# Degree accumulation of the graph convolution regrouped from 128 places by 49 blocks to 64 low by 98 high indices, with a fold back to the block layout

A Trainium2 kernel in raw Bass, reviewed for correctness before it was run.

## The reference

~~~python
import numpy as np
import jax
import jax.numpy as jnp
def _softmax(x, axis=-1):
    return jax.nn.softmax(x, axis=axis)
def _gelu(x):
    return jax.nn.gelu(x, approximate=True)
def _silu(x):
    return jax.nn.silu(x)
def _sigmoid(x):
    return jax.nn.sigmoid(x)
def _layernorm(x, axis=-1, eps=1e-05):
    m = jnp.mean(x, axis=axis, keepdims=True)
    v = jnp.var(x, axis=axis, keepdims=True)
    return (x - m) / jnp.sqrt(v + eps)
def _scatter_add(tgt, idx, src, axis=0):
    return tgt.at[idx].add(src)
def _segment_sum(src, seg, n):
    return jax.ops.segment_sum(src, seg, n)
kernel_name = 'mk_gnn_ffn_d1_gnn_r8_b256ce'
def setup_inputs(seed: int=0):
    np.random.seed(seed)
    _w = jnp.asarray
    def _rec_inputs():
        import jax
        import jax.numpy as jnp
        _gk = jax.random.key(seed)
        x = -0.0002117 + 1 * jax.random.normal(jax.random.fold_in(_gk, 1), (6250, 256), jnp.float32)
        src = jax.random.randint(jax.random.fold_in(_gk, 2), (200000,), 0, 6250, jnp.int32)
        dst = jax.random.randint(jax.random.fold_in(_gk, 3), (200000,), 0, 6250, jnp.int32)
        _o = jnp.argsort(dst, stable=True)
        src = src[_o]
        dst = dst[_o]
        edge_weight = jax.random.uniform(jax.random.fold_in(_gk, 12), (200000,), jnp.float32, 0.0, 0.999999)
        return (x, src, dst, edge_weight)
    x, src, dst, edge_weight = _rec_inputs()
    def _L0_gnn_setup():
        import jax, jax.numpy as jnp
        import numpy as np
        IN_C, HID_C, LAT_C = (256, 64, 32)
        def gcn_conv(x, src, dst, ew, W, b):
            N = x.shape[0]
            deg = jax.ops.segment_sum(ew, dst, num_segments=N)
            dis = jnp.where(deg > 0, jax.lax.rsqrt(jnp.maximum(deg, 1e-12)), 0.0)
            norm = dis[src] * ew * dis[dst]
            h = x @ W
            out = jax.ops.segment_sum(norm[:, None] * h[src], dst, num_segments=N)
            return out + b
        def add_self_loops(edge_index, edge_weight, N, dtype):
            loop = jnp.arange(N, dtype=edge_index.dtype)
            src = jnp.concatenate([edge_index[0], loop])
            dst = jnp.concatenate([edge_index[1], loop])
            ew = jnp.concatenate([edge_weight, jnp.ones((N,), dtype=dtype)])
            return (src, dst, ew)
        key = jax.random.key(seed)
        ks = jax.random.split(key, 12)
        N, E = (12500, 156250)
        x = jax.random.normal(ks[0], (N, IN_C), dtype=jnp.float32)
        edge_index = jax.random.randint(ks[1], (2, E), 0, N, dtype=jnp.int64)
        edge_weight = jax.random.uniform(ks[2], (E,), dtype=jnp.float32)
        s = 0.05
        return {'x': x, 'edge_index': edge_index, 'edge_weight': edge_weight, 'W1': jax.random.normal(ks[3], (IN_C, HID_C), jnp.float32) * s, 'b1': jnp.zeros((HID_C,), jnp.float32), 'W2': jax.random.normal(ks[4], (HID_C, LAT_C), jnp.float32) * s, 'b2': jnp.zeros((LAT_C,), jnp.float32), 'Wd1': jax.random.normal(ks[5], (LAT_C, HID_C), jnp.float32) * s, 'bd1': jnp.zeros((HID_C,), jnp.float32), 'Wd2': jax.random.normal(ks[6], (HID_C, IN_C), jnp.float32) * s, 'bd2': jnp.zeros((IN_C,), jnp.float32)}
    _L0_gnn_all = _L0_gnn_setup()
    _L0_gnn_in = {k: v for k, v in _L0_gnn_all.items() if k in ('W1', 'b1', 'W2', 'b2', 'Wd1', 'bd1', 'Wd2', 'bd2')}
    del _L0_gnn_all
    def _L0_ffn_setup():
        import jax, jax.numpy as jnp
        import numpy as np
        B, S, D, F, E, K = (8, 256, 256, 1024, 8, 2)
        key = jax.random.key(seed)
        ks = jax.random.split(key, 10)
        s = 0.02
        return {'x': jax.random.normal(ks[0], (B, S, D), dtype=jnp.float32), 'Wr': jax.random.normal(ks[1], (D, E), dtype=jnp.float32) * s, 'W1s': jax.random.normal(ks[2], (D, F), dtype=jnp.float32) * s, 'b1s': jnp.zeros((F,), dtype=jnp.float32), 'W2s': jax.random.normal(ks[3], (F, D), dtype=jnp.float32) * s, 'b2s': jnp.zeros((D,), dtype=jnp.float32), 'W1p': jax.random.normal(ks[4], (E, D, F), dtype=jnp.float32) * s, 'b1p': jnp.zeros((E, F), dtype=jnp.float32), 'W2p': jax.random.normal(ks[5], (E, F, D), dtype=jnp.float32) * s, 'b2p': jnp.zeros((E, D), dtype=jnp.float32)}
    _L0_ffn_all = _L0_ffn_setup()
    _L0_ffn_in = {k: v for k, v in _L0_ffn_all.items() if k in ('Wr', 'W1s', 'b1s', 'W2s', 'b2s', 'W1p', 'b1p', 'W2p', 'b2p')}
    del _L0_ffn_all
    return {'x': x, 'src': src, 'dst': dst, 'edge_weight': edge_weight, 'L0_gnn_W1': _L0_gnn_in['W1'], 'L0_gnn_b1': _L0_gnn_in['b1'], 'L0_gnn_W2': _L0_gnn_in['W2'], 'L0_gnn_b2': _L0_gnn_in['b2'], 'L0_gnn_Wd1': _L0_gnn_in['Wd1'], 'L0_gnn_bd1': _L0_gnn_in['bd1'], 'L0_gnn_Wd2': _L0_gnn_in['Wd2'], 'L0_gnn_bd2': _L0_gnn_in['bd2'], 'L0_ffn_Wr': _L0_ffn_in['Wr'], 'L0_ffn_W1s': _L0_ffn_in['W1s'], 'L0_ffn_b1s': _L0_ffn_in['b1s'], 'L0_ffn_W2s': _L0_ffn_in['W2s'], 'L0_ffn_b2s': _L0_ffn_in['b2s'], 'L0_ffn_W1p': _L0_ffn_in['W1p'], 'L0_ffn_b1p': _L0_ffn_in['b1p'], 'L0_ffn_W2p': _L0_ffn_in['W2p'], 'L0_ffn_b2p': _L0_ffn_in['b2p']}
def reference(x, src, dst, edge_weight, L0_gnn_W1, L0_gnn_b1, L0_gnn_W2, L0_gnn_b2, L0_gnn_Wd1, L0_gnn_bd1, L0_gnn_Wd2, L0_gnn_bd2, L0_ffn_Wr, L0_ffn_W1s, L0_ffn_b1s, L0_ffn_W2s, L0_ffn_b2s, L0_ffn_W1p, L0_ffn_b1p, L0_ffn_W2p, L0_ffn_b2p):
    import jax
    import jax.numpy as jnp
    def _L0_gnn_ref(x, edge_index, edge_weight, W1, b1, W2, b2, Wd1, bd1, Wd2, bd2):
        import jax, jax.numpy as jnp
        import numpy as np
        IN_C, HID_C, LAT_C = (256, 64, 32)
        def gcn_conv(x, src, dst, ew, W, b):
            N = x.shape[0]
            deg = jax.ops.segment_sum(ew, dst, num_segments=N)
            dis = jnp.where(deg > 0, jax.lax.rsqrt(jnp.maximum(deg, 1e-12)), 0.0)
            norm = dis[src] * ew * dis[dst]
            h = x @ W
            out = jax.ops.segment_sum(norm[:, None] * h[src], dst, num_segments=N)
            return out + b
        def add_self_loops(edge_index, edge_weight, N, dtype):
            loop = jnp.arange(N, dtype=edge_index.dtype)
            src = jnp.concatenate([edge_index[0], loop])
            dst = jnp.concatenate([edge_index[1], loop])
            ew = jnp.concatenate([edge_weight, jnp.ones((N,), dtype=dtype)])
            return (src, dst, ew)
        N = x.shape[0]
        src, dst, ew = add_self_loops(edge_index, edge_weight, N, x.dtype)
        h = jax.nn.relu(gcn_conv(x, src, dst, ew, W1, b1))
        z = jax.nn.relu(gcn_conv(h, src, dst, ew, W2, b2))
        d = jax.nn.relu(z @ Wd1 + bd1)
        x_hat = jax.nn.sigmoid(d @ Wd2 + bd2)
        return x_hat
    def _L0_ffn_ref(x, Wr, W1s, b1s, W2s, b2s, W1p, b1p, W2p, b2p):
        import jax, jax.numpy as jnp
        import numpy as np
        B, S, D, F, E, K = (8, 256, 256, 1024, 8, 2)
        gelu = lambda t: jax.nn.gelu(t, approximate=False)
        shared = gelu(x @ W1s + b1s) @ W2s + b2s
        rw = jax.nn.softmax(x @ Wr, axis=-1)
        topw, topi = jax.lax.top_k(rw, K)
        topw = topw / jnp.sum(topw, axis=-1, keepdims=True)
        mask = jnp.sum(jax.nn.one_hot(topi, E, dtype=topw.dtype) * topw[..., None], axis=-2)
        h = gelu(jnp.einsum('bsd,edf->bsef', x, W1p) + b1p)
        priv = jnp.einsum('bsef,efd->bsed', h, W2p) + b2p
        routed = jnp.einsum('bsed,bse->bsd', priv, mask)
        return shared + routed
    edge_index = jnp.stack([src, dst])
    x = x + _L0_gnn_ref(_layernorm(x, axis=-1), edge_index, edge_weight, L0_gnn_W1, L0_gnn_b1, L0_gnn_W2, L0_gnn_b2, L0_gnn_Wd1, L0_gnn_bd1, L0_gnn_Wd2, L0_gnn_bd2)
    x = x + _L0_ffn_ref(_layernorm(x, axis=-1)[None], L0_ffn_Wr, L0_ffn_W1s, L0_ffn_b1s, L0_ffn_W2s, L0_ffn_b2s, L0_ffn_W1p, L0_ffn_b1p, L0_ffn_W2p, L0_ffn_b2p)[0]
    return x
_drawn_inputs = setup_inputs
def setup_inputs(seed=0):
    import zlib
    import numpy as np
    out = dict(_drawn_inputs(seed))
    spreads = {'L0_gnn_b1': (0.0, 0.8),
     'L0_gnn_b2': (0.0, 0.8),
     'L0_gnn_bd1': (0.0, 0.71),
     'L0_gnn_bd2': (0.0, 0.299),
     'L0_ffn_b1s': (0.0, 0.277),
     'L0_ffn_b2s': (0.0, 0.1),
     'L0_ffn_b1p': (0.0, 0.366),
     'L0_ffn_b2p': (0.0, 0.1)}
    factors = {'edge_weight': 8.0,
     'L0_gnn_W1': 8.0,
     'L0_gnn_W2': 8.0,
     'L0_gnn_Wd1': 8.0,
     'L0_gnn_Wd2': 5.221}
    for name, (base, spread) in spreads.items():
        noise = np.random.default_rng([zlib.crc32(name.encode()), seed]).standard_normal(out[name].shape)
        drawn = base * np.exp(spread * noise) if base else spread * noise
        out[name] = jnp.asarray(drawn.astype(out[name].dtype))
    for name, factor in factors.items():
        out[name] = (out[name] * factor).astype(out[name].dtype)
    return out
~~~

## The kernel before

This version passed the check below.

Parts that the change does not touch are left out, as marked.

~~~python
import concourse.bass as bass
from concourse import mybir
from contextlib import ExitStack
def gnn_moe_kernel(nc, x, src, dst, ew, gw1, gb1, gw2, gb2, wd1, bd1, wd2, bd2,
                   wr, w1s, b1s, w2s, b2s, w1p, b1p, w2p, b2p, out):
    f32, i32, u32 = mybir.dt.float32, mybir.dt.int32, mybir.dt.uint32
    ALU, ACT, AX = mybir.AluOpType, mybir.ActivationFunctionType, mybir.AxisListType
    P = 128
    N, D = x.shape
    E = src.shape[0]
    H, L = gw2.shape
    NE = wr.shape[1]
    F = w1s.shape[1]
    KD, KF = D // P, F // P
    NB = -(-N // P)
    NP = NB * P
    LASTB = N - (NB - 1) * P
    UC, UD = 8, 16
    UA = 5
    NTILE = -(-E // (P * 2 * UD)) * 2 * UD
    RB = -(-NTILE // P)
    NG = NTILE // UC
    assert NTILE % (2 * UC) == 0 and NTILE == 2 * UD * NB
    FULL = E // P
    REST = E - FULL * P
    TS = 7
    NT = NB // TS
    assert NB == NT * TS and NE == 8
    EPS = 1e-5
    g1_dram = nc.dram_tensor("g1_table", (NP, H), f32).ap()
    g2_dram = nc.dram_tensor("g2_table", (NP, L), f32).ap()
    span_dram = nc.dram_tensor("span_scratch", (2, RB * P // UC), i32).ap()
    UT = 2 * P
    UMAX = N * 2 // UT + NE
    x_dram = nc.dram_tensor("expert_rows", ((UMAX + 1) * UT, D), f32).ap()
    y_dram = nc.dram_tensor("expert_results", ((UMAX + 1) * UT, D), f32).ap()
    with ExitStack() as ctx:
        graph = ExitStack()
        def sb(name, shape, dt=f32):
            return ctx.enter_context(nc.sbuf_tensor(name, shape, dt))
        def sbg(name, shape, dt=f32):
            return graph.enter_context(nc.sbuf_tensor(name, shape, dt))
        def sem(name):
            return ctx.enter_context(nc.semaphore(name))
        sums = ctx.enter_context(nc.psum_tensor("psum", [P, 8 * 512], f32))
        bank = [sums[:, i * 512:(i + 1) * 512] for i in range(8)]
        xr = sb("xr", [P, NB, D])
        xT = sb("xT", [P, KD, NP])
        tri = sb("tri", [P, P])
        ones = sb("ones", [P, P])
        ident = sb("ident", [P, P])
        valid = sb("valid", [P, 1])
        mv = sb("mv", [P, NB, 2])
# ... lines 54 to 56 left out
        slots = sb("slots", [P, NB, 2])
        ends = sb("ends", [1, NE], i32)
        edges = sbg("edges", [P, 3, RB * P])
        iota = sbg("iota", [P, P])
        base = sbg("base", [P, NB])
        acc = sbg("acc", [P, NB * H])
        def acc_of(C):
            return acc[:, 0:NB * C].rearrange("p (b c) -> p b c", c=C)
        dis = sbg("dis", [P, NB])
        stat = sbg("stat", [P, NB, 6])
        tmp = sbg("tmp", [P, NB])
        half = sbg("half", [P, NB])
        spans = sbg("spans", [1, 3, NG], i32)
        nmr = sbg("nmr", [P, NB])
        xn = sbg("xn", [P, 2, D])
        dst_block, dst_place, dst_neg = (xT[:, 0, k * NTILE:(k + 1) * NTILE] for k in range(3))
        def pow_neg_half(pool, out_, in_):
            return nc.gpsimd.tensor_tensor(out_, in_, half[:, :], ALU.pow)
        with ExitStack() as c1:
            rows = [c1.enter_context(nc.sbuf_tensor(f"rows{k}", [P, RB, P], f32)) for k in range(3)]
            irow = c1.enter_context(nc.sbuf_tensor("irow", [P, RB, P], i32))
            mm = c1.enter_context(nc.sbuf_tensor("mm", [P, 2, RB], f32))
            mmg = c1.enter_context(nc.sbuf_tensor("mmg", [RB, 2, P // UC], f32))
            mmi = c1.enter_context(nc.sbuf_tensor("mmi", [RB, 2, P // UC], i32))
            q4 = c1.enter_context(nc.sbuf_tensor("q4", [1, 2, RB * P // UC], i32))
            q4f = c1.enter_context(nc.sbuf_tensor("q4f", [1, 2, NG], f32))
            nvf = c1.enter_context(nc.sbuf_tensor("nvf", [1, 2, NG], f32))
            dsti = c1.enter_context(nc.sbuf_tensor("dsti", [P, NTILE], i32))
            iotai = c1.enter_context(nc.sbuf_tensor("iotai", [P, P + NB], i32))
            zer = c1.enter_context(nc.sbuf_tensor("zer", [1, NG], f32))
            s_pad, s_src, s_dst, s_ew = sem("pad_set"), sem("src_in"), sem("dst_in"), sem("ew_in")
            s_x, s_xpad, s_conv, s_id = sem("x_in"), sem("xpad_set"), sem("rows_ready"), sem("consts_set")
            s_tp, s_ev, s_mm, s_mmt = sem("edges_transposed"), sem("edges_copied"), sem("minmax_ready"), sem("minmax_transposed")
            s_blk, s_sd, s_sl, s_ch, s_ch2, s_srcc = sem("blocks_ready"), sem("span_stored"), sem("span_loaded"), sem("vchain"), sem("pchain"), sem("src_used")
            block = c1.enter_context(nc.Block())
            RBF = FULL // P
            RR = FULL - RBF * P
# ... lines 94 to 118 left out
            def _(pool):
# ... lines 120 to 125 left out
                pool.iota(iotai[:, 0:P], pattern=[[1, P]], base=0, channel_multiplier=0)
                pool.iota(iotai[:, P:P + NB], pattern=[[P, NB]], base=0, channel_multiplier=0).then_inc(s_ch2, 1)
                pool.wait_ge(s_ch2, 1)
                pool.affine_select(out=tri[:, :], in_=tri[:, :], compare_op=ALU.is_gt, fill=0.0,
# ... lines 130 to 135 left out
            def _(v):
# ... lines 137 to 147 left out
                v.tensor_reduce(mm[:, 0, :], rows[1][:, :, :], AX.X, ALU.min)
                v.tensor_reduce(mm[:, 1, :], rows[1][:, :, :], AX.X, ALU.max).then_inc(s_mm, 1)
                v.wait_ge(s_ew, 48)
                v.wait_ge(s_src, 48)
                v.tensor_copy(rows[0][:, :, :], irow[:, :, :]).then_inc(s_conv, 1)
                v.wait_ge(s_mmt, 1)
                link(v.tensor_reduce(mmg[:, 0, :], bank[0][0:RB, 0:P].rearrange("p (g u) -> p g u", u=UC), AX.X, ALU.min))
                link(v.tensor_reduce(mmg[:, 1, :], bank[0][0:RB, P:2 * P].rearrange("p (g u) -> p g u", u=UC), AX.X, ALU.max))
                link(v.tensor_copy(mmi[:, :, :], mmg[:, :, :]))
                v.tensor_scalar(mmi[:, :, :], mmi[:, :, :], 7, None, ALU.arith_shift_right).then_inc(s_blk, 1)
                k = 0
                for b0 in range(0, RB, 4):
                    for a in range(3):
                        k += 1
                        v.wait_ge(s_tp, k)
                        w = min(4, RB - b0) * P
                        v.tensor_copy(edges[:, a, b0 * P:b0 * P + w], bank[1 + (k - 1) % 4][:, 0:w]).then_inc(s_ev, 1)
                v.wait_ge(s_sl, 16)
                link(v.tensor_copy(q4f[:, :, :], q4[:, :, 0:NG]))
                v.wait_ge(s_id, 1)
                before, more = nvf[:, 0, :], nvf[:, 1, :]
                first, last = q4f[:, 0, :], q4f[:, 1, :]
                link(v.tensor_copy(spans[:, 0, :], first))
                link(v.tensor_scalar(spans[:, 1, :], last, 1.0, None, ALU.add))
                link(v.tensor_tensor(more, last, first, ALU.subtract))
                link(v.tensor_tensor_scan(before, more, zer[:, :], 0.0, ALU.add, ALU.add))
                link(v.tensor_tensor(before, before, more, ALU.subtract))
                link(v.tensor_tensor(before, before, first, ALU.subtract))
                link(v.tensor_scalar(spans[:, 2, :], before, float(NB), None, ALU.add))
                d = edges[:, 1, 0:NTILE]
                link(v.tensor_copy(dsti[:, :], d))
                link(v.tensor_scalar(dsti[:, :], dsti[:, :], P.bit_length() - 1, None, ALU.arith_shift_right))
                link(v.tensor_copy(dst_block, dsti[:, :]))
                link(v.scalar_tensor_tensor(out=dst_place, in0=dst_block, scalar=float(-P), in1=d, op0=ALU.mult, op1=ALU.add))
                v.tensor_scalar(dst_neg, dst_place, -1.0, None, ALU.mult)
                v.wait_ge(s_x, 80)
                for t in range(NB):
                    last = v.bn_stats(stat[:, t, :], xr[:, t, :])
                link(last)
                for t in range(NB):
                    last = v.bn_aggr(mv[:, t, :], stat[:, t, :])
                link(last)
                link(v.tensor_scalar(tmp[:, :], mv[:, :, 1], EPS, None, ALU.add))
                v.tensor_copy(iota[:, :], iotai[:, 0:P])
                v.tensor_copy(base[:, :], iotai[:, P:P + NB])
            @block.tensor
            def _(pe):
                pe.wait_ge(s_id, 1)
                pe.wait_ge(s_mm, 1)
                pe.transpose(bank[0][0:RB, 0:P], mm[:, 0, :], ident[:, :])
                pe.transpose(bank[0][0:RB, P:2 * P], mm[:, 1, :], ident[:, :]).then_inc(s_mmt, 1)
                pe.wait_ge(s_conv, 1)
                k = 0
# ... lines 201 to 208 left out
        def edge_pass(name, C, table):
            U = UC
            groups = NG
            with ExitStack() as c:
                oh = [c.enter_context(nc.sbuf_tensor(f"oh{k}_{name}", [P, U, P], f32)) for k in range(3)]
                rel = c.enter_context(nc.sbuf_tensor(f"rel_{name}", [P, 3, U], f32))
                cols = c.enter_context(nc.sbuf_tensor(f"cols_{name}", [P, 2, 2, U], f32))
                idx = c.enter_context(nc.sbuf_tensor(f"idx_{name}", [P, 2, U], u32))
                msg = c.enter_context(nc.sbuf_tensor(f"msg_{name}", [P, 2, U, C], f32))
# ... lines 218 to 224 left out
                def _(act):
                    with nc.scalar.Fori(0, groups // 2) as i:
                        for s in range(2):
                            g = i * 2 + s
                            act.wait_ge(s_vec, g + 1)
                            act.activation(cols[:, s, :, :], edges[:, 1:3, bass.ds(g * U, U)], ACT.Copy).then_inc(s_cols, 1)
                            act.wait_ge(s_pe, g + 1)
                            act.activation(idx[:, s, :], edges[:, 0, bass.ds(g * U, U)], ACT.Copy).then_inc(s_idx, 1)
                @block.gpsimd
                def _(pool):
# ... lines 235 to 248 left out
                def _(v):
# ... lines 250 to 252 left out
                    def build(a, s, k, mine):
                        v.tensor_scalar(rel[:, k, :], cols[:, s, 0, :], base[:, bass.ds(a, 1)], None, ALU.subtract).then_inc(s_rel[k], 1)
                        v.wait_ge(s_rel[k], mine)
                        for j in range(U):
                            last = v.tensor_scalar(oh[k][:, j, :], iota[:, :], rel[:, k, j:j + 1], cols[:, s, 1, j:j + 1], ALU.is_equal, ALU.mult)
                        last.then_inc(s_oh[k], 1)
                    with nc.vector.Fori(0, groups // 2) as i:
                        for s in range(2):
# ... lines 261 to 265 left out
                            with nc.vector.If(end > first + 1):
                                shift = extra(v, g)
                                with nc.vector.Fori(first + 1, end) as a:
                                    v.wait_ge(s_mm[2], shift + a)
                                    build(a, s, 2, shift + a)
                                    v.wait_ge(s_oh[2], shift + a)
                            v.sem_inc(s_seen, 1)
                            v.wait_ge(s_oh[s], i + 1)
                            v.sem_inc(s_vec, 1)
                @block.tensor
                def _(pe):
# ... lines 277 to 284 left out
                    pe.sem_inc(s_mm[2], NB + 1)
                    def add(a, s, k):
                        for j in range(U):
                            last = pe.matmul(sums[:, bass.ds(a * C, C)], oh[k][:, j, :], msg[:, s, j, :], start=False, stop=True,
                                             skip_group_check=True)
                        last.then_inc(s_mm[k], 1)
                    with nc.tensor.Fori(0, groups // 2) as i:
                        for s in range(2):
# ... lines 293 to 298 left out
                            with nc.tensor.If(end > first + 1):
                                shift = extra(pe, g)
                                with nc.tensor.Fori(first + 1, end) as a:
                                    pe.wait_ge(s_oh[2], shift + a)
                                    add(a, s, 2)
                                pe.wait_ge(s_mm[2], shift + end)
                                pe.sem_inc(s_rows, 1)
                            pe.wait_ge(s_mm[s], i + 2)
                            pe.sem_inc(s_pe, 1)
        with ExitStack() as c:
# ... lines 309 to 311 left out
            def _(pool):
                pow_neg_half(pool, rstd[:, :], tmp[:, :]).then_inc(s_r, 1)
            @block.vector
            def _(v):
                v.wait_ge(s_r, 1)
                v.scalar_tensor_tensor(out=nmr[:, :], in0=mv[:, :, 0], scalar=-1.0, in1=rstd[:, :], op0=ALU.mult, op1=ALU.mult)
        def normalise(block, name, s_extra=None):
            s_n, s_t, s_e = sem(f"normed_{name}"), sem(f"transposed_{name}"), sem(f"xT_{name}")
            @block.vector
            def _(v):
                with nc.vector.Fori(0, NT) as i:
                    for j in range(TS):
                        t = i * TS + j
                        v.wait_ge(s_t, t + 1)
                        v.tensor_scalar(xn[:, 0, :], xr[:, bass.ds(t, 1), :].rearrange("p a d -> p (a d)"),
                                        mv[:, bass.ds(t, 1), 0:1].rearrange("p a b -> p (a b)"),
                                        rstd[:, bass.ds(t, 1)], ALU.subtract, ALU.mult).then_inc(s_n, 1)
            @block.tensor
            def _(pe):
# ... lines 331 to 348 left out
        def make_table(name, K, pieces, lhsT_of, w_tile, C, table):
            with ExitStack() as c:
# ... lines 351 to 353 left out
                def _(pe):
                    for t in range(NB):
                        if t >= 2:
                            pe.wait_ge(s_s, t - 1)
                        for k in range(pieces):
                            last = pe.matmul(bank[t % 2][:, 0:C], lhsT_of(k, t), w_tile[0:K, k, :], start=(k == 0), stop=(k == pieces - 1))
                        last.then_inc(s_h, 1)
                @block.vector
                def _(v):
                    for t in range(NB):
                        v.wait_ge(s_h, t + 1)
                        v.tensor_scalar(acc[:, t * C:(t + 1) * C], bank[t % 2][:, 0:C], dis[:, t:t + 1], None, ALU.mult).then_inc(s_s, 1)
                @block.sync
                def _(sp):
                    sp.wait_ge(s_s, NB)
                    sp.dma_start(table.rearrange("(b p) c -> p b c", p=P), acc_of(C)).then_inc(s_d, 16)
                    sp.wait_ge(s_d, 16)
        with ExitStack() as cg:
            w1t = cg.enter_context(nc.sbuf_tensor("gw1_sb", [P, KD, H], f32))
            w2t = cg.enter_context(nc.sbuf_tensor("gw2_sb", [H, 1, L], f32))
            b1row = cg.enter_context(nc.sbuf_tensor("gb1_sb", [P, H], f32))
            b2row = cg.enter_context(nc.sbuf_tensor("gb2_sb", [P, L], f32))
            wd1t = cg.enter_context(nc.sbuf_tensor("wd1_sb", [L, H], f32))
            wd2t = cg.enter_context(nc.sbuf_tensor("wd2_sb", [H + 1, D], f32))
            bd1c = cg.enter_context(nc.sbuf_tensor("bd1_sb", [H, 1], f32))
            with ExitStack() as c:
                s_w = sem("gnn_weights_in")
                block = c.enter_context(nc.Block())
                @block.sync
                def _(sp):
                    sp.dma_start(w1t[:, :, :], gw1.rearrange("(k p) h -> p k h", p=P)).then_inc(s_w, 16)
                    sp.dma_start(w2t[:, 0, :], gw2).then_inc(s_w, 16)
                    sp.dma_start(b1row[:, :], gb1.rearrange("(o h) -> o h", o=1).broadcast_to([P, H])).then_inc(s_w, 16)
                    sp.dma_start(b2row[:, :], gb2.rearrange("(o h) -> o h", o=1).broadcast_to([P, L])).then_inc(s_w, 16)
                    sp.dma_start(wd1t[:, :], wd1).then_inc(s_w, 16)
                    sp.dma_start(wd2t[0:H, :], wd2).then_inc(s_w, 16)
                    sp.dma_start(wd2t[H:H + 1, :], bd2.rearrange("(o h) -> o h", o=1)).then_inc(s_w, 16)
                    sp.dma_start(bd1c[:, :], bd1.rearrange("(h o) -> h o", o=1)).then_inc(s_w, 16)
                    sp.wait_ge(s_w, 128)
            with ExitStack() as c:
                UV = UD - UA
                ohp = c.enter_context(nc.sbuf_tensor("onehot_place", [P, 2, UD, P], f32))
                ohb = c.enter_context(nc.sbuf_tensor("onehot_block", [P, 2, UD, NB], f32))
                wob = c.enter_context(nc.sbuf_tensor("weighted_block", [P, 2, UD, NB], f32))
                sq = c.enter_context(nc.sbuf_tensor("square", [P, 2, UA, P], f32))
                xt = c.enter_context(nc.sbuf_tensor("xt", [P, KD, P], f32))
                s_p, s_b, s_wb, s_sq, s_pa, s_u, s_go = (sem(w) for w in (
                    "place_onehots", "block_onehots", "weighted", "squares", "place_onehots_act", "degrees_added", "weigh_started"))
                s_n, s_t, s_x, s_h, s_a = (sem(w) for w in ("row_normed", "row_transposed", "xt_ready", "h1_psum", "h1_copied"))
                block = c.enter_context(nc.Block())
                def spread(cols, u, n):
                    return cols.unsqueeze(2).broadcast_to([P, u, n])
                @block.vector
                def _(v):
                    with nc.vector.Fori(0, NB) as i:
                        for s in range(2):
                            g = i * 2 + s
                            v.wait_ge(s_u, g + 1)
                            v.tensor_tensor(ohb[:, s, :, :], iota[:, 0:NB].unsqueeze(1).broadcast_to([P, UD, NB]),
                                            spread(dst_block[:, bass.ds(g * UD, UD)], UD, NB), ALU.is_equal).then_inc(s_b, 1)
                            v.tensor_tensor(ohp[:, s, 0:UV, :], iota[:, :].unsqueeze(1).broadcast_to([P, UV, P]),
                                            spread(dst_place[:, bass.ds(g * UD, UV)], UV, P), ALU.is_equal).then_inc(s_p, 1)
                @block.gpsimd
                def _(pool):
                    with nc.gpsimd.Fori(0, NB) as i:
                        for s in range(2):
                            g = i * 2 + s
                            pool.wait_ge(s_b, g + 1)
                            pool.sem_inc(s_go, 1)
                            pool.tensor_tensor(wob[:, s, :, :], ohb[:, s, :, :], spread(edges[:, 2, bass.ds(g * UD, UD)], UD, NB),
                                               ALU.mult).then_inc(s_wb, 1)
                @block.scalar
                def _(act):
                    def copy_h(t):
                        act.wait_ge(s_h, t + 1)
                        act.activation(acc[:, bass.ds(t * H, H)], bank[1][:, 0:H], ACT.Copy).then_inc(s_a, 1)
                    def places(i, s):
                        g = i * 2 + s
                        act.wait_ge(s_u, g + 1)
                        for j in range(UA):
                            last = act.activation(sq[:, s, j, :], iota[:, :], ACT.Square, bias=dst_neg[:, bass.ds(g * UD + UV + j, 1)])
                        last.then_inc(s_sq, 1)
                        act.wait_ge(s_sq, g + 1)
                        act.activation(ohp[:, s, UV:UD, :], sq[:, s, :, :], ACT.Relu, bias=ones[:, 0:1], scale=-1.0).then_inc(s_pa, 1)
                    act.sem_inc(s_x, 1)
                    act.sem_inc(s_a, 1)
                    def normalise_row(t):
                        act.activation(xn[:, 0, :], xr[:, bass.ds(t, 1), :].rearrange("p a d -> p (a d)"), ACT.Identity,
                                       bias=nmr[:, bass.ds(t, 1)], scale=rstd[:, bass.ds(t, 1)]).then_inc(s_n, 1)
                    def copy_xt(t):
                        act.wait_ge(s_t, t + 1)
                        act.activation(xt[:, :, :], bank[0][:, 0:KD * P].rearrange("p (k c) -> p k c", k=KD), ACT.Copy).then_inc(s_x, 1)
                    normalise_row(0)
                    places(0, 0)
                    copy_xt(0)
                    places(0, 1)
                    with nc.scalar.Fori(0, NB - 1) as i:
                        normalise_row(i + 1)
                        places(i + 1, 0)
                        copy_h(i)
                        copy_xt(i + 1)
                        places(i + 1, 1)
                    copy_h(NB - 1)
                @block.tensor
                def _(pe):
                    pe.matmul(bank[7][:, 0:NB], ident[:, :], ones[:, 0:NB], start=True, stop=True).then_inc(s_go, 1)
                    pe.sem_inc(s_u, 2)
                    def degrees(i, s):
                        g = i * 2 + s
                        pe.wait_ge(s_p, g + 1)
                        pe.wait_ge(s_pa, g + 1)
                        pe.wait_ge(s_wb, g + 1)
                        for j in range(UD):
                            last = pe.matmul(bank[7][:, 0:NB], ohp[:, s, j, :], wob[:, s, j, :], start=False, stop=True, skip_group_check=True)
                        last.then_inc(s_u, 1)
                    with nc.tensor.Fori(0, NB) as i:
                        degrees(i, 0)
                        pe.wait_ge(s_n, i + 1)
                        pe.wait_ge(s_x, i + 1)
                        for k in range(KD):
                            last = pe.transpose(bank[0][:, k * P:(k + 1) * P], xn[:, 0, k * P:(k + 1) * P], ident[:, :])
                        last.then_inc(s_t, 1)
                        degrees(i, 1)
                        pe.wait_ge(s_x, i + 2)
                        pe.wait_ge(s_a, i + 1)
                        for k in range(KD):
                            last = pe.matmul(bank[1][:, 0:H], xt[:, k, :], w1t[:, k, :], start=(k == 0), stop=(k == KD - 1))
                        last.then_inc(s_h, 1)
            with ExitStack() as c:
                s_v, s_m, s_p, s_d = sem("dis_step"), sem("degree_ready"), sem("degree_root"), sem("table1_stored")
                block = c.enter_context(nc.Block())
                @block.vector
                def _(v):
                    v.tensor_scalar(tmp[:, :], bank[7][:, 0:NB], 1e-12, None, ALU.max).then_inc(s_m, 1)
                    v.tensor_scalar(dis[:, :], bank[7][:, 0:NB], 0.0, None, ALU.is_gt).then_inc(s_v, 1)
                    v.wait_ge(s_p, 1)
                    v.wait_ge(s_v, 1)
                    v.tensor_tensor(dis[:, :], dis[:, :], mv[:, :, 1], ALU.mult).then_inc(s_v, 1)
                    v.wait_ge(s_v, 2)
                    v.tensor_tensor(acc_of(H), acc_of(H), dis[:, :].unsqueeze(2).broadcast_to([P, NB, H]), ALU.mult).then_inc(s_v, 1)
                @block.gpsimd
                def _(pool):
                    pool.wait_ge(s_m, 1)
                    pow_neg_half(pool, mv[:, :, 1], tmp[:, :]).then_inc(s_p, 1)
                @block.sync
                def _(sp):
                    sp.wait_ge(s_v, 3)
                    sp.dma_start(g1_dram.rearrange("(b p) c -> p b c", p=P), acc_of(H)).then_inc(s_d, 16)
                    sp.wait_ge(s_d, 16)
            edge_pass("c1", H, g1_dram)
            hT = xT[:, 0, :]
            def finish_conv(name, C, brow):
                with ExitStack() as c:
                    s_c, s_t, s_e = sem(f"relu_{name}"), sem(f"hT_psum_{name}"), sem(f"hT_{name}")
                    block = c.enter_context(nc.Block())
                    @block.vector
                    def _(v):
                        a = acc_of(C)
                        v.tensor_tensor(a, sums[:, 0:NB * C].rearrange("p (b c) -> p b c", c=C), dis[:, :].unsqueeze(2).broadcast_to([P, NB, C]), ALU.mult).then_inc(s_c, 1)
                        v.wait_ge(s_c, 1)
                        v.tensor_tensor(a, a, brow[:, :].unsqueeze(1).broadcast_to([P, NB, C]), ALU.add).then_inc(s_c, 1)
                        v.wait_ge(s_c, 2)
                        v.tensor_scalar(a, a, 0.0, None, ALU.max).then_inc(s_c, 1)
                    @block.tensor
                    def _(pe):
                        pe.wait_ge(s_c, 3)
                        for q, t0 in enumerate(range(0, NB, 4)):
                            if q >= 2:
# ... lines 522 to 535 left out
            with ExitStack() as c:
                s_d, s_dr, s_y, s_sg, s_x1, s_st = sem("d_psum"), sem("d_relu"), sem("xhat_psum"), sem("sigmoid"), sem("x1"), sem("stats2")
                s_one, s_pw = sem("ones_row"), sem("rstd2")
                sg = c.enter_context(nc.sbuf_tensor("sg", [P, 2, D], f32))
                block = c.enter_context(nc.Block())
                dT = xT[:, 1, :]
                NQ = -(-NP // 512)
                @block.tensor
                def _(pe):
                    for q in range(NQ):
                        w = min(512, NP - q * 512)
                        if q >= 2:
                            pe.wait_ge(s_dr, q - 1)
                        pe.matmul(bank[q % 2][0:H, 0:w], wd1t[:, :], hT[0:L, q * 512:q * 512 + w], start=True, stop=True).then_inc(s_d, 1)
                    pe.wait_ge(s_one, 1)
                    pe.wait_ge(s_dr, NQ)
                    for t in range(NB):
                        if t >= 2:
                            pe.wait_ge(s_sg, t - 1)
                        pe.matmul(bank[2 + t % 2][:, 0:D], dT[0:H + 1, t * P:(t + 1) * P], wd2t[:, :], start=True, stop=True).then_inc(s_y, 1)
                @block.scalar
                def _(act):
                    for q in range(NQ):
                        w = min(512, NP - q * 512)
                        act.wait_ge(s_d, q + 1)
                        act.activation(dT[0:H, q * 512:q * 512 + w], bank[q % 2][0:H, 0:w], ACT.Relu, bias=bd1c[:, :]).then_inc(s_dr, 1)
                    for t in range(NB):
                        act.wait_ge(s_y, t + 1)
# ... lines 564 to 567 left out
                def _(v):
                    v.memset(dT[H:H + 1, :], 1.0).then_inc(s_one, 1)
                    for t in range(NB):
                        v.wait_ge(s_sg, t + 1)
                        v.tensor_tensor(xr[:, t, :], xr[:, t, :], sg[:, t % 2, :], ALU.add).then_inc(s_x1, 1)
                    v.wait_ge(s_x1, NB)
                    for t in range(NB):
# ... lines 575 to 580 left out
                    v.wait_ge(s_st, 2)
                    v.tensor_scalar(tmp[:, :], mv[:, :, 1], EPS, None, ALU.add).then_inc(s_st, 1)
                @block.gpsimd
                def _(pool):
                    pool.wait_ge(s_st, 3)
                    pow_neg_half(pool, rstd[:, :], tmp[:, :]).then_inc(s_pw, 1)
        with ExitStack() as c:
            block = c.enter_context(nc.Block())
            normalise(block, "ln2")
        graph.close()
        with ExitStack() as c:
            def sbr(name, shape, dt=f32):
                return c.enter_context(nc.sbuf_tensor(name, shape, dt))
# ... lines 594 to 620 left out
            def _(pool):
                pool.memset(zer[:, :], 0.0)
                pool.iota(ei[:, :], pattern=[[1, NE]], base=0, channel_multiplier=0).then_inc(s_i, 1)
            @block.tensor
            def _(pe):
                pe.wait_ge(s_w, 48)
                pe.transpose(bank[1][:, 0:(NE + 1) * KF], b1r[:, :], ident[0:(NE + 1) * KF, 0:(NE + 1) * KF]).then_inc(s_bt, 1)
                for t in range(NB):
                    for k in range(KD):
# ... lines 630 to 632 left out
                pe.matmul(bank[2][:, 0:NB * NE], tri[:, :], both[:, :, :].rearrange("p b e -> p (b e)"), start=True, stop=True)
                pe.matmul(bank[3][:, 0:NB * NE], ones[:, :], both[:, :, :].rearrange("p b e -> p (b e)"), start=True, stop=True).then_inc(s_cnt, 1)
            @block.scalar
            def _(act):
# ... lines 637 to 639 left out
            def _(v):
# ... lines 641 to 663 left out
                link(v.tensor_tensor(both[:, :, :], eq[:, 0, :, :], eq[:, 1, :, :], ALU.add))
                v.tensor_scalar(both[:, NB - 1, :], both[:, NB - 1, :], valid[:, :], None, ALU.mult).then_inc(s_both, 1)
                v.wait_ge(s_cnt, 1)
                count = bank[3][:, 0:NB * NE].rearrange("p (b e) -> p b e", e=NE)
# ... lines 668 to 689 left out
        KH = KF // 2
# ... lines 691 to 705 left out
        TG = 4
        STEPS = (NB - 1) // TG
        PH = STEPS
        assert NB - 1 == TG * STEPS and 2 * PH * 2 == NB - 1
        class Shared:
            def __init__(self, name, t0, rest):
                self.t0, self.rest = t0, rest
                self.s_h, self.s_gl, self.s_y, self.s_yd, self.s_b = (sem(f"{w}_{name}") for w in ("h_psum", "gelu", "y_psum", "y_added", "bias_added"))
            def tensor(self, pe, u, t, W=UT):
                rows = lambda k: xT[:, k, bass.ds(t * P, W)]
                up(pe, w1s_t, rows, 0, W).then_inc(self.s_h, 1)
# ... lines 717 to 726 left out
            def vector(self, v, u, t, W=UT):
                for h in range(W // P):
                    o = xr[:, bass.ds(t + h, 1), :].rearrange("p a d -> p (a d)")
                    last = v.tensor_tensor(o, o, b2s_t[:, :], ALU.add)
                last.then_inc(self.s_b, 1)
                v.wait_ge(self.s_b, u + 1)
                v.wait_ge(self.s_y, u + 1)
                for h in range(W // P):
# ... lines 735 to 748 left out
        with ExitStack() as c:
            xn4 = c.enter_context(nc.sbuf_tensor("xn4", [P, TG, D], f32))
            idx = c.enter_context(nc.sbuf_tensor("slot_of", [P, TG, 2], u32))
            zeros = c.enter_context(nc.sbuf_tensor("zeros", [P, 2, D], f32))
# ... lines 753 to 757 left out
            def _(sp):
                sp.dma_start(w1s_t[:, :, :], w1s.rearrange("(k p) f -> p k f", p=P)).then_inc(s_ws, 16)
                sp.dma_start(w2s_t[:, :, :], w2s.rearrange("(k p) d -> p k d", p=P)).then_inc(s_ws, 16)
                sp.dma_start(b2s_t[:, :], b2s.rearrange("(o d) -> o d", o=1).broadcast_to([P, D])).then_inc(s_ws, 16)
                sp.wait_ge(s_zs, 1)
                for e in range(NE):
# ... lines 764 to 780 left out
            def _(v):
                v.memset(zeros[:, :, :], 0.0).then_inc(s_zs, 1)
                def prepare(i, j, t):
# ... lines 784 to 786 left out
                    v.tensor_scalar(xn4[:, j, :], xr[:, bass.ds(t, 1), :].rearrange("p a d -> p (a d)"),
                                    mv[:, bass.ds(t, 1), 0:1].rearrange("p a b -> p (a b)"),
                                    rstd[:, bass.ds(t, 1)], ALU.subtract, ALU.mult).then_inc(s_n, 1)
                for j in range(TG):
                    prepare(0, j, j)
# ... lines 792 to 798 left out
            def _(pool):
                pool.wait_ge(s_z, 16 * (NE + 1))
                def scatter(n, j, rows):
                    pool.wait_ge(s_n, n + 1)
                    pool.sem_inc(s_go, 1)
                    for k in range(2):
                        pool.indirect_dma_start(out=x_dram, out_offset=bass.IndirectOffsetOnAxis(ap=idx[0:rows, j, k:k + 1], axis=0),
                                                in_=xn4[0:rows, j, :], in_offset=None).then_inc(s_sc[j], 16)
                with nc.gpsimd.Fori(0, STEPS) as i:
                    for j in range(TG):
# ... lines 809 to 812 left out
        with ExitStack() as c:
            w1t = c.enter_context(nc.sbuf_tensor("w1_sb", [P, 2, KD, F], f32))
            w2t = c.enter_context(nc.sbuf_tensor("w2_sb", [P, 2, KF, D], f32))
            b2t = c.enter_context(nc.sbuf_tensor("b2_sb", [P, 2, D], f32))
            xin = c.enter_context(nc.sbuf_tensor("xin", [P, 2, D], f32))
            xu = c.enter_context(nc.sbuf_tensor("xu", [P, KD, UT], f32))
            ysb = c.enter_context(nc.sbuf_tensor("ysb", [P, 2, D], f32))
# ... lines 820 to 829 left out
            def _(pool):
                for e in range(NE):
# ... lines 832 to 835 left out
                    pool.dma_start(w2t[:, e % 2, :, :], w2p[e].rearrange("(k p) d -> p k d", p=P)).then_inc(s_w[e % 2], 16)
                    pool.dma_start(b2t[:, e % 2, :], b2p[e].rearrange("(o d) -> o d", o=1).broadcast_to([P, D])).then_inc(s_w[e % 2], 16)
            @block.sync
            def _(sp):
# ... lines 840 to 902 left out
        with ExitStack() as c:
            got = c.enter_context(nc.sbuf_tensor("got", [P, TG, 2, D], f32))
            idx = c.enter_context(nc.sbuf_tensor("result_of", [P, TG, 2], u32))
# ... lines 906 to 928 left out
            def _(v):
                def request(t, j):
                    v.tensor_copy(idx[:, j, :], slots[:, bass.ds(t, 1), :].rearrange("p a k -> p (a k)")).then_inc(s_ix, 1)
                def combine(i, j, t, rows=P, more=None):
                    v.wait_ge(s_g[j], i * 32 + 32)
                    o = xr[0:rows, bass.ds(t, 1), :].rearrange("p a d -> p (a d)")
                    for k in range(2):
                        w = topw[0:rows, bass.ds(t, 1), k:k + 1].rearrange("p a b -> p (a b)")
                        v.scalar_tensor_tensor(out=o, in0=got[0:rows, j, k, :], scalar=w, in1=o, op0=ALU.mult, op1=ALU.add).then_inc(s_cm, 1)
                        v.wait_ge(s_cm, t * 2 + k + 1)
                for j in range(TG):
# ... lines 940 to 963 left out
_INS = ['x', 'src', 'dst', 'edge_weight', 'L0_gnn_W1', 'L0_gnn_b1', 'L0_gnn_W2', 'L0_gnn_b2', 'L0_gnn_Wd1', 'L0_gnn_bd1',
        'L0_gnn_Wd2', 'L0_gnn_bd2', 'L0_ffn_Wr', 'L0_ffn_W1s', 'L0_ffn_b1s', 'L0_ffn_W2s', 'L0_ffn_b2s', 'L0_ffn_W1p',
        'L0_ffn_b1p', 'L0_ffn_W2p', 'L0_ffn_b2p']
def kernel(**inputs):
# ... lines 968 to 973 left out
    for name in _INS:
        a = _np.ascontiguousarray(inputs[name])
        arrays[f"in_{name}_dram"] = a
        args.append(nc.dram_tensor(f"in_{name}_dram", a.shape, _mybir.dt.from_np(a.dtype), kind="ExternalInput").ap())
    shape = inputs['x'].shape
    args.append(nc.dram_tensor("out_0_dram", tuple(shape), _mybir.dt.float32, kind="ExternalOutput").ap())
# ... lines 980 to 983 left out
~~~

## The change

The weighted in-degree of each node is a one-hot matmul over edge tiles. This version splits the destination index into a low part of 6 bits and a high part of 98 values. The weighted low one-hot becomes a 64-column stationary operand and the high one-hot the moving one, which shrinks the widest one-hot from 128 to 98 columns. Two small matmuls, one with the identity and one with a shifted identity, then fold the `[64, 98]` degrees back into the `[128, 49]` layout that `dis` uses.

~~~diff
--- before.py
+++ after.py
@@ -16,8 +16,10 @@
     NP = NB * P
     LASTB = N - (NB - 1) * P
     UC, UD = 8, 16
     UA = 5
+    P2 = P // 2
+    NH = NP // P2
     NTILE = -(-E // (P * 2 * UD)) * 2 * UD
     RB = -(-NTILE // P)
     NG = NTILE // UC
     assert NTILE % (2 * UC) == 0 and NTILE == 2 * UD * NB
@@ -68,9 +70,9 @@
         half = sbg("half", [P, NB])
         spans = sbg("spans", [1, 3, NG], i32)
         nmr = sbg("nmr", [P, NB])
         xn = sbg("xn", [P, 2, D])
-        dst_block, dst_place, dst_neg = (xT[:, 0, k * NTILE:(k + 1) * NTILE] for k in range(3))
+        dst_low, dst_high, dst_neg = (xT[:, 0, k * NTILE:(k + 1) * NTILE] for k in range(3))
         def pow_neg_half(pool, out_, in_):
             return nc.gpsimd.tensor_tensor(out_, in_, half[:, :], ALU.pow)
         with ExitStack() as c1:
             rows = [c1.enter_context(nc.sbuf_tensor(f"rows{k}", [P, RB, P], f32)) for k in range(3)]
@@ -175,12 +177,12 @@
                 link(v.tensor_tensor(before, before, first, ALU.subtract))
                 link(v.tensor_scalar(spans[:, 2, :], before, float(NB), None, ALU.add))
                 d = edges[:, 1, 0:NTILE]
                 link(v.tensor_copy(dsti[:, :], d))
-                link(v.tensor_scalar(dsti[:, :], dsti[:, :], P.bit_length() - 1, None, ALU.arith_shift_right))
-                link(v.tensor_copy(dst_block, dsti[:, :]))
-                link(v.scalar_tensor_tensor(out=dst_place, in0=dst_block, scalar=float(-P), in1=d, op0=ALU.mult, op1=ALU.add))
-                v.tensor_scalar(dst_neg, dst_place, -1.0, None, ALU.mult)
+                link(v.tensor_scalar(dsti[:, :], dsti[:, :], P2.bit_length() - 1, None, ALU.arith_shift_right))
+                link(v.tensor_copy(dst_high, dsti[:, :]))
+                v.scalar_tensor_tensor(out=dst_low, in0=dst_high, scalar=float(-P2), in1=d, op0=ALU.mult, op1=ALU.add)
+                v.tensor_scalar(dst_neg, dst_high, -1.0, None, ALU.mult)
                 v.wait_ge(s_x, 80)
                 for t in range(NB):
                     last = v.bn_stats(stat[:, t, :], xr[:, t, :])
                 link(last)
@@ -391,15 +393,15 @@
                     sp.dma_start(bd1c[:, :], bd1.rearrange("(h o) -> h o", o=1)).then_inc(s_w, 16)
                     sp.wait_ge(s_w, 128)
             with ExitStack() as c:
                 UV = UD - UA
-                ohp = c.enter_context(nc.sbuf_tensor("onehot_place", [P, 2, UD, P], f32))
-                ohb = c.enter_context(nc.sbuf_tensor("onehot_block", [P, 2, UD, NB], f32))
-                wob = c.enter_context(nc.sbuf_tensor("weighted_block", [P, 2, UD, NB], f32))
-                sq = c.enter_context(nc.sbuf_tensor("square", [P, 2, UA, P], f32))
+                ohh = c.enter_context(nc.sbuf_tensor("onehot_high", [P, 2, UD, NH], f32))
+                ohl = c.enter_context(nc.sbuf_tensor("onehot_low", [P, 2, UD, P2], f32))
+                wol = c.enter_context(nc.sbuf_tensor("weighted_low", [P, 2, UD, P2], f32))
+                sq = c.enter_context(nc.sbuf_tensor("square", [P, 2, UA, NH], f32))
                 xt = c.enter_context(nc.sbuf_tensor("xt", [P, KD, P], f32))
-                s_p, s_b, s_wb, s_sq, s_pa, s_u, s_go = (sem(w) for w in (
-                    "place_onehots", "block_onehots", "weighted", "squares", "place_onehots_act", "degrees_added", "weigh_started"))
+                s_p, s_b, s_wt1, s_sq, s_pa, s_u, s_go = (sem(w) for w in (
+                    "high_onehots", "low_onehots", "weighted", "squares", "high_onehots_act", "degrees_added", "weigh_started"))
                 s_n, s_t, s_x, s_h, s_a = (sem(w) for w in ("row_normed", "row_transposed", "xt_ready", "h1_psum", "h1_copied"))
                 block = c.enter_context(nc.Block())
                 def spread(cols, u, n):
                     return cols.unsqueeze(2).broadcast_to([P, u, n])
@@ -408,21 +410,21 @@
                     with nc.vector.Fori(0, NB) as i:
                         for s in range(2):
                             g = i * 2 + s
                             v.wait_ge(s_u, g + 1)
-                            v.tensor_tensor(ohb[:, s, :, :], iota[:, 0:NB].unsqueeze(1).broadcast_to([P, UD, NB]),
-                                            spread(dst_block[:, bass.ds(g * UD, UD)], UD, NB), ALU.is_equal).then_inc(s_b, 1)
-                            v.tensor_tensor(ohp[:, s, 0:UV, :], iota[:, :].unsqueeze(1).broadcast_to([P, UV, P]),
-                                            spread(dst_place[:, bass.ds(g * UD, UV)], UV, P), ALU.is_equal).then_inc(s_p, 1)
+                            v.tensor_tensor(ohl[:, s, :, :], iota[:, 0:P2].unsqueeze(1).broadcast_to([P, UD, P2]),
+                                            spread(dst_low[:, bass.ds(g * UD, UD)], UD, P2), ALU.is_equal).then_inc(s_b, 1)
+                            v.tensor_tensor(ohh[:, s, 0:UV, :], iota[:, 0:NH].unsqueeze(1).broadcast_to([P, UV, NH]),
+                                            spread(dst_high[:, bass.ds(g * UD, UV)], UV, NH), ALU.is_equal).then_inc(s_p, 1)
                 @block.gpsimd
                 def _(pool):
                     with nc.gpsimd.Fori(0, NB) as i:
                         for s in range(2):
                             g = i * 2 + s
                             pool.wait_ge(s_b, g + 1)
                             pool.sem_inc(s_go, 1)
-                            pool.tensor_tensor(wob[:, s, :, :], ohb[:, s, :, :], spread(edges[:, 2, bass.ds(g * UD, UD)], UD, NB),
-                                               ALU.mult).then_inc(s_wb, 1)
+                            pool.tensor_tensor(wol[:, s, :, :], ohl[:, s, :, :], spread(edges[:, 2, bass.ds(g * UD, UD)], UD, P2),
+                                               ALU.mult).then_inc(s_wt1, 1)
                 @block.scalar
                 def _(act):
                     def copy_h(t):
                         act.wait_ge(s_h, t + 1)
@@ -430,12 +432,12 @@
                     def places(i, s):
                         g = i * 2 + s
                         act.wait_ge(s_u, g + 1)
                         for j in range(UA):
-                            last = act.activation(sq[:, s, j, :], iota[:, :], ACT.Square, bias=dst_neg[:, bass.ds(g * UD + UV + j, 1)])
+                            last = act.activation(sq[:, s, j, :], iota[:, 0:NH], ACT.Square, bias=dst_neg[:, bass.ds(g * UD + UV + j, 1)])
                         last.then_inc(s_sq, 1)
                         act.wait_ge(s_sq, g + 1)
-                        act.activation(ohp[:, s, UV:UD, :], sq[:, s, :, :], ACT.Relu, bias=ones[:, 0:1], scale=-1.0).then_inc(s_pa, 1)
+                        act.activation(ohh[:, s, UV:UD, :], sq[:, s, :, :], ACT.Relu, bias=ones[:, 0:1], scale=-1.0).then_inc(s_pa, 1)
                     act.sem_inc(s_x, 1)
                     act.sem_inc(s_a, 1)
                     def normalise_row(t):
                         act.activation(xn[:, 0, :], xr[:, bass.ds(t, 1), :].rearrange("p a d -> p (a d)"), ACT.Identity,
@@ -455,17 +457,17 @@
                         places(i + 1, 1)
                     copy_h(NB - 1)
                 @block.tensor
                 def _(pe):
-                    pe.matmul(bank[7][:, 0:NB], ident[:, :], ones[:, 0:NB], start=True, stop=True).then_inc(s_go, 1)
+                    pe.matmul(bank[7][0:P2, 0:NH], ident[:, 0:P2], ones[:, 0:NH], start=True, stop=True).then_inc(s_go, 1)
                     pe.sem_inc(s_u, 2)
                     def degrees(i, s):
                         g = i * 2 + s
                         pe.wait_ge(s_p, g + 1)
                         pe.wait_ge(s_pa, g + 1)
-                        pe.wait_ge(s_wb, g + 1)
+                        pe.wait_ge(s_wt1, g + 1)
                         for j in range(UD):
-                            last = pe.matmul(bank[7][:, 0:NB], ohp[:, s, j, :], wob[:, s, j, :], start=False, stop=True, skip_group_check=True)
+                            last = pe.matmul(bank[7][0:P2, 0:NH], wol[:, s, j, :], ohh[:, s, j, :], start=False, stop=True, skip_group_check=True)
                         last.then_inc(s_u, 1)
                     with nc.tensor.Fori(0, NB) as i:
                         degrees(i, 0)
                         pe.wait_ge(s_n, i + 1)
@@ -480,13 +482,26 @@
                             last = pe.matmul(bank[1][:, 0:H], xt[:, k, :], w1t[:, k, :], start=(k == 0), stop=(k == KD - 1))
                         last.then_inc(s_h, 1)
             with ExitStack() as c:
                 s_v, s_m, s_p, s_d = sem("dis_step"), sem("degree_ready"), sem("degree_root"), sem("table1_stored")
+                s_s, s_c = sem("degrees_copied"), sem("degrees_by_block")
+                low_high = c.enter_context(nc.sbuf_tensor("degrees", [P2, NH], f32))
+                shift = c.enter_context(nc.sbuf_tensor("shift", [P2, P], f32))
                 block = c.enter_context(nc.Block())
+                @block.tensor
+                def _(pe):
+                    pe.wait_ge(s_s, 1)
+                    for h, place in enumerate((ident[0:P2, :], shift[:, :])):
+                        last = pe.matmul(bank[6][:, 0:NB], place, low_high[:, :].rearrange("r (b h) -> r h b", h=2)[:, h, :], start=(h == 0), stop=(h == 1))
+                    last.then_inc(s_c, 1)
                 @block.vector
                 def _(v):
-                    v.tensor_scalar(tmp[:, :], bank[7][:, 0:NB], 1e-12, None, ALU.max).then_inc(s_m, 1)
-                    v.tensor_scalar(dis[:, :], bank[7][:, 0:NB], 0.0, None, ALU.is_gt).then_inc(s_v, 1)
+                    v.memset(shift[:, 0:P2], 0.0)
+                    v.tensor_copy(shift[:, P2:P], ident[0:P2, 0:P2])
+                    v.tensor_copy(low_high[:, :], bank[7][0:P2, 0:NH]).then_inc(s_s, 1)
+                    v.wait_ge(s_c, 1)
+                    v.tensor_scalar(tmp[:, :], bank[6][:, 0:NB], 1e-12, None, ALU.max).then_inc(s_m, 1)
+                    v.tensor_scalar(dis[:, :], bank[6][:, 0:NB], 0.0, None, ALU.is_gt).then_inc(s_v, 1)
                     v.wait_ge(s_p, 1)
                     v.wait_ge(s_v, 1)
                     v.tensor_tensor(dis[:, :], dis[:, :], mv[:, :, 1], ALU.mult).then_inc(s_v, 1)
                     v.wait_ge(s_v, 2)
~~~

## The check

The check is the build for the chip, then a run in the instruction-level simulator with its race detector on. The run must end, and the outputs must be finite and agree with the reference within bounds. The ways it can end:

A. it passes
B. a data race: two accesses to the same memory (SBUF, PSUM or DRAM) that nothing orders, a PSUM bank conflict among them
C. a semaphore race: a wait that different increments can meet, or an increment or clear that is not ordered with a wait and can change what the wait sees
D. deadlock or hang: instructions wait on each other for ever, whether the build finds the cycle, the simulator stops, or the run times out
E. NaN or inf turns up in an output or on the way
F. wrong values: finite, but they differ from the reference by more than the check allows
G. a read of memory that was never written or still holds another tile's data, or an access out of bounds
H. the build refuses the kernel: no space, an operand or instruction that the hardware rules do not allow, or a check of the builder such as low-precision accumulation
I. the chip stops the program with an error

## The review, before the run

**Sizes.** N = 6250 gives NB = 49, NP = 6272, NH = 6272 / 64 = 98 and NTILE = 1568. The three index arrays take 3 × 1568 = 4704 of the 6272 columns of `xT[:, 0, :]`. `iota` and `ones` are 128 wide, so `0:NH` and `0:P2` stay inside them.

**Index split.** `P2.bit_length() - 1` is 6, so `dst_high = d >> 6`, at most 6249 >> 6 = 97. `dst_low = d - 64 * dst_high` lies in 0..63. `dst_high` is linked before both readers. `dst_low` and `dst_neg` are not linked, but both are first read in a later Block. The old `dst_neg`, and `iota` and `base`, rely on the same Block end.

**One-hots.** VectorE writes all 16 rows of `ohl[:, s]` and rows 0..10 of `ohh[:, s]`. ScalarE writes rows 11..15 as `Relu(1 - (iota - high)^2)`, which is exact for small integers. `dst_neg` is now the negated high index, matching `iota[:, 0:NH]` in `sq`. GpSimd fills all of `wol[:, s]`. No column that a matmul reads is left unwritten.

**Semaphores in the degree loop.** The counts are as before. `s_p`, `s_pa` and `s_wt1` rise once per group, and PE waits for `g + 1` on each. `s_u` starts at 2, so `v.wait_ge(s_u, g + 1)` lets group g in once `degrees` g-2 has finished. That is the last user of slot `g % 2`, and its completion implies GpSimd's read of `ohl`. `s_go` has no waiter in this block.

**Accumulation in bank 7.** The opening matmul is `ident[:, 0:P2]` against `ones[:, 0:NH]`: K = 128, M = 64, N = 98. It writes 1 (the self loop) into exactly `[0:64, 0:98]` with `start=True`. Every later matmul covers the same rectangle with `start=False`, so each adds onto a written element. `wol.T @ ohh` gives `[low, high]`, the layout intended. Other matmuls in the loop use banks 0 and 1.

**The fold.** This place deserves the least trust.
- Node = 64·high + low, block = high // 2, place = 64·(high % 2) + low.
- The view `"r (b h) -> r h b"` with h = 2 puts column 2b + h at `[h, b]`, with an element step of 2.
- For h = 0, `ident[0:P2, :]` sends row r to partition r. For h = 1, `shift` holds the identity in columns 64..127 and sends row r to partition 64 + r. These match the node formula.
- Both matmuls write all of `bank[6][:, 0:NB]`, zeros included, with `start=(h == 0)`. The sum is complete on 128 partitions.
- K = 64 starts at partition 0 for both operands.

**Ordering in the fold.** `shift` is written by two VectorE instructions without an increment, ahead of the copy that carries `s_s`. The engine completes in order, and the passing code used the same form for `mm[:, 0, :]` under `s_mm`. PE waits for `s_s`, VectorE waits for `s_c` on the last matmul, and only then reads bank 6. Bank 7 is read in a Block after its writers. `s_m`, `s_p` and the values 1, 2, 3 of `s_v` are unchanged, so there is no cycle.

**Bank 6 afterwards.** `edge_pass("c1", ...)` uses 49 × 64 = 3136 columns, banks 0 to 6. Bank 6 now arrives dirty. Banks 0 and 1 already arrived dirty in the passing version, so the pass's own initialisation has to cope with that.

**Space.** The degree buffers fall from 35072 to 33872 bytes per partition. The two new tensors take 904 bytes and are released with their stack. Two more semaphores are held to the end; a rough count of the visible ones stays below the 256 on the core, of which some are reserved.

**Numerics.** One-hot factors are exact in fp32, and only the summation order moves. The fold multiplies by 0 and 1. Zero times a finite degree adds nothing, and degrees are at least 1.

**Names.** No shown line still uses `dst_block`, `dst_place`, `ohp`, `ohb`, `wob` or `s_wb`. `shift` in `edge_pass` is local to its own functions.

Chances: A 91%, B 2%, C 1%, D 1%, E 0.5%, F 2%, G 0.5%, H 1.5%, I 0.5%.

Forecast: A

## The result

The version passed the check.

## Why

Most of the risky places close on a line of code, and the run agrees.

**Opening value and accumulation.** The self loop is seeded by `pe.matmul(bank[7][0:P2, 0:NH], ident[:, 0:P2], ones[:, 0:NH], start=True, stop=True)`. Its output rectangle is the one that every `start=False` matmul in `degrees` writes. On the Trainium skill's PSUM page, a starting matmul clears the written-bits of the whole bank in its quadrants but sets only the columns it writes. Had the seed kept `0:NB`, columns 49 to 97 would have been left clear. The first adding matmul would then have overwritten them, and nodes 3136 and up would have lost their self loop: finite, wrong values (not run).

**The two makers of `ohh`.** VectorE compares with `dst_high`. ScalarE squares `iota[:, 0:NH]` plus a bias taken from `dst_neg`. The change moves `dst_neg` to `v.tensor_scalar(dst_neg, dst_high, -1.0, None, ALU.mult)`. Negating `dst_low`, the direct rename of the old line, would have placed 5 of every 16 edge columns by their low index instead of their high one (not run).

**The dropped `link`.** The `dst_low` line no longer carries one. That is sound because `dst_neg` now reads `dst_high`, whose copy is linked, and `dst_low` has no reader before a later Block. With `dst_neg` still reading `dst_low`, the same edit would have left a same-engine read with nothing ordering it (not run).

**Slot reuse.** After `pe.sem_inc(s_u, 2)`, the wait `v.wait_ge(s_u, g + 1)` passes once `degrees` has finished groups 0 to g-2. `degrees` itself waits on `s_p`, `s_pa` and `s_wt1` at `g + 1`. So every writer of a slot is done, as is GpSimd's read of `ohl`, before the slot is rewritten. ScalarE has the same `s_u` wait, which covers `sq` and its rows of `ohh`.

**The fold.** Node 64·high + low lies in block high // 2, at place 64·(high % 2) + low. The view `"r (b h) -> r h b"` puts even highs at h = 0 and odd highs at h = 1. `ident[0:P2, :]` sends row r to partition r, and `shift` sends it to 64 + r. Both matmuls write all of `bank[6][:, 0:NB]`, with `start=(h == 0)`, so they sum. Writing `(h b)` in place of `(b h)` would have permuted the nodes, and the shapes would still have fitted (not run).

**Order in the fold.** PE waits for `s_s`, which sits on the last of three VectorE instructions. VectorE reads bank 6 only after `v.wait_ge(s_c, 1)`, and the increment is on the last matmul. In this fold no two engines meet in bank 6 or bank 7.

**What the evidence does not settle.** The body of `link` and the start of `edge_pass` are left out. The pass shows that, in the simulator, one fewer `link` call hangs nothing, and that bank 6 arriving with data in it does no harm. Which lines secure that cannot be read here. Whether the change is faster is not shown.

## On a chip

The writes of `shift` carry no increment of their own; PE learns of them through `s_s` on a later VectorE copy. The Trainium skill's page on VectorE says the drain between two of its instructions is not a data-visibility fence, but what it measures are reads by the same engine that wrote, so this case stays open for a run on a chip. Nothing shown is a chip run.

## The review in hindsight

The forecast was right. The step that decided it was working the fold through with the node formula, "block = high // 2, place = 64·(high % 2) + low", and checking the view and both placement matrices against it. The second was noticing that the seed and the later matmuls cover the same `[0:64, 0:98]` rectangle.

Three places were thinner than they read. "The engine completes in order" rests on the precedent of `mm[:, 0, :]` in the passing version, not on a line that orders the `shift` writes.

The review also noted that `dst_low` and `dst_neg` are not linked, but did not remark that the chain now has one `link` call fewer than before. If any wait elsewhere held a fixed total for that chain, the loss could hang it. The helper's lines are left out, so this could only have been flagged, not closed.

The slot argument was spelled out for VectorE only. ScalarE's `sq` and its rows of `ohh` rest on the same `s_u` wait.

## What to carry to other kernels

When an accumulator in PSUM changes shape, check that the matmul that starts the group covers exactly the columns and partitions of those that add to it: the Trainium skill's PSUM page says the start clears the bank's bits in the quadrants it writes, but sets them only for the columns it writes, and there on all 32 partitions of each quadrant. When an index is split in a new way, write the formula from index to partition and column, and hold every producer of a one-hot and every rearranged view against it. When a wait or a chained step is dropped, name the next reader of that buffer and the line that orders it.
